# A change to a kernel

A Trainium2 kernel in raw Bass. Each change is traced through the code before it is run; then its result is given, and at the end why.

## The inputs

From the reference program:

~~~python
kernel_name = 'mk_gnn_resnorm_d4_gnn_r64_3ea19b'
~~~

The reference program's inputs, by name, type and shape:

~~~text
x: float32 [100000, 64]
src: int32 [50000]
dst: int32 [50000]
edge_attr_16: float32 [50000, 16]
L0_gnn_W: float32 [64, 64]
L0_gnn_c: float32 [1]
L1_gnn_W1_1: float32 [64, 64]
L1_gnn_W2_1: float32 [64, 64]
L1_gnn_W1_2: float32 [64, 64]
L1_gnn_W2_2: float32 [64, 64]
L2_gnn_W: float32 [64, 256]
L2_gnn_att_src: float32 [1, 4, 64]
L2_gnn_att_dst: float32 [1, 4, 64]
L2_gnn_bias: float32 [64]
L3_gnn_W: float32 [64, 64]
L3_gnn_a: float32 [144, 1]
~~~

## The kernel

This version passes the check below. Parts that the changes do not touch are left out, as marked.

~~~python
import math
from contextlib import ExitStack
import concourse.bass as bass
from concourse import mybir
F32 = mybir.dt.float32
I32 = mybir.dt.int32
BF16 = mybir.dt.bfloat16
F16 = mybir.dt.float16
ALU = mybir.AluOpType
ACT = mybir.ActivationFunctionType
AX = mybir.AxisListType
P = 128
D = 64
# ... lines 14 to 16 left out
GROUP = 8
NODES = P * GROUP
CH = -(-N // NODES)
# ... lines 20 to 38 left out
        self.slot = r % unroll
        self.k = i + r // unroll
def stages(eng, count, unroll, skew, body, tail=0):
    def single(n):
        body(*[Chunk(0, n - s, unroll) if 0 <= n - s < count else None for s in range(skew + 1)])
    first = skew + unroll
    for n in range(first):
        single(n)
    loops = (count - first - tail) // unroll
    with eng.Fori(0, loops) as i:
        for u in range(unroll):
            body(*[Chunk(i, first + u - s, unroll) for s in range(skew + 1)])
    for n in range(first + loops * unroll, count + skew):
        single(n)
class Engine:
    def __init__(self, sem, names):
        self.sem, self.names, self.next = sem, names.split(), 0
    def done(self, instruction, name):
        assert self.names[self.next % len(self.names)] == name, (name, self.names[self.next % len(self.names)])
        self.next += 1
        instruction.then_inc(self.sem, 1)
    def after(self, n, name):
        return n * len(self.names) + self.names.index(name) + 1
# ... lines 62 to 80 left out
            def sb(name, shape, dt):
                return ctx.enter_context(nc.sbuf_tensor(name, shape, dt))
# ... lines 83 to 92 left out
            loaded, split, turn, stored = (sem(f"lay_{x}{s}") for x in ("loaded", "split", "turn", "stored"))
# ... lines 94 to 137 left out
        def sb(label, shape, dt=F32):
            return ctx.enter_context(nc.sbuf_tensor(f"{name}_{label}", shape, dt))
# ... lines 140 to 147 left out
        turned = [ps(f"turned{h}", [W, EDGES]) for h in range(2)]
# ... lines 149 to 156 left out
                def body(c0, c1, c2):
                    if c0:
                        h, k = c0.slot, c0.k
                        sp.wait_ge(scanned[h], k)
                        sp.dma_start(same[:, h, :], g.same_row[s][:, bass.ds(c0.n * EDGES, EDGES)]
                                     .to_broadcast([W, EDGES])).then_inc(same_loaded[h], 16)
# ... lines 163 to 205 left out
                def body(c0, c1, c2):
                    if c1:
                        h, k = c1.slot, c1.k
                        a.wait_ge(unflipped[h], k + 1)
                        a.wait_ge(filed[h], k * 16 * JT)
                        a.activation(out[:, h, :, :].rearrange("p j w -> p (j w)"), back[h][:, :],
                                     ACT.Copy).then_inc(out_ready[h], 1)
# ... lines 213 to 247 left out
        def sb(label, shape, dt=F32):
            return ctx.enter_context(nc.sbuf_tensor(f"su_{label}", shape, dt))
# ... lines 250 to 252 left out
        att = sb("att", [P, 2, HEADS, D])
# ... lines 254 to 263 left out
        const, loaded, pe_done, act_done, dve, pooled = (sem(f"su_{x}") for x in (
            "const", "loaded", "pe", "act", "dve", "pooled"))
# ... lines 266 to 356 left out
                step(v.tensor_scalar(c["clip"], c["1/sqrt"], CLIP, None, ALU.mult))
# ... lines 358 to 363 left out
        def sb(label, shape, dt=F32):
            return ctx.enter_context(nc.sbuf_tensor(f"pr_{label}", shape, dt))
# ... lines 366 to 371 left out
        squares = sb("squares", [P, 2, 2, GROUP, D])
        turned = [ps(f"turned{h}", [P, GROUP // 2 * P]) for h in range(2)]
        prod = [[ps(f"prod{h}{b}", [P, 2, 2, D + 2]) for b in range(2)] for h in range(2)]
        loaded, stored = sem.quad("pr_loaded"), sem.quad("pr_stored")
        turn_dve, turn_act, turn_pe = Engine(sem("pr_dve"), "f0 sum"), Engine(sem("pr_act"), "sqx xt"), Engine(sem("pr_pe"), "turn")
# ... lines 377 to 446 left out
                        a.wait_ge(turn_pe.sem, turn_pe.after(n, "turn"))
# ... lines 448 to 577 left out
        def sb(label, shape, dt=F32):
            return ctx.enter_context(nc.sbuf_tensor(f"pl_{label}", shape, dt))
# ... lines 580 to 583 left out
        loaded, stored, ready = (sem.quad(f"pl_{x}") for x in ("loaded", "stored", "ready"))
# ... lines 585 to 588 left out
                def body(c0, c1, c2):
                    if c0:
                        sp.wait_ge(stored[c0.slot], c0.k * 16)
                        sp.dma_start(flat(y[:, c0.slot, :, :]), chunk_rows(g.Y, c0.n, D)).then_inc(loaded[c0.slot], 16)
                    if c2:
                        sp.wait_ge(ready[c2.slot], c2.k + 1)
                        sp.dma_start(chunk_rows(g.T0, c2.n, D + 2), flat(row[:, c2.slot, :, :])).then_inc(stored[c2.slot], 16)
# ... lines 596 to 606 left out
                        made.done(v.tensor_tensor(t1[:, b, :, :], y[:, h, :, :], per_node("s1").to_broadcast([P, GROUP, D]), ALU.mult), "t1")
# ... lines 608 to 616 left out
def sort_edges(nc, g, src, dst, l3_a, attr, sem):
    ctx = ExitStack()
    with ctx:
        def sb(name, shape, dt):
            return ctx.enter_context(nc.sbuf_tensor(name, shape, dt))
# ... lines 622 to 633 left out
        base = sb("sort_base", [P, 2 * LOW + 2 * HIGH], F32)
        before = sb("sort_before", [P, P], BF16)
# ... lines 636 to 651 left out
        loaded, const, made, dve, counted = (sem(x) for x in (
            "sort_loaded", "sort_const", "sort_made", "sort_dve", "sort_counted"))
# ... lines 654 to 778 left out
        for high in range(2):
# ... lines 780 to 788 left out
            with nc.Block() as block:
                @block.sync
                def _(sp):
                    def body(c0, c1, c2):
                        if c0:
                            h = c0.slot
                            sp.wait_ge(filed[h], c0.k * (16 * PAIRS))
                            for s in range(ORDERS):
                                rows = source[s][bass.ds(c0.n * EDGES, EDGES), :]
                                sp.dma_start(stage[:, h, s, :, :],
                                             rows.rearrange("(t p) k -> p t k", p=P)).then_inc(read[h], 16)
                    stages(sp, EC, 4, 2, body)
                @block.vector
                def _(v):
                    def body(c0, c1, c2):
# ... lines 804 to 815 left out
                        for k in range(PAIRS):
                            tile, s = k // 2, k % 2
                            if c2:
                                h = c2.slot
                                v.wait_ge(summed, c2.n * PAIRS + k + 1)
                                v.tensor_tensor_reduce(
                                    out=junk[:, s, 0:width], in0=ranks[s][:, 0:width], in1=hot_rows(c2, k),
                                    scale=1.0, scalar=0.0, op0=ALU.mult, op1=ALU.add,
# ... lines 824 to 876 left out
def attend_edges(nc, g, name, s, kind, own, others, target, sem):
# ... lines 878 to 885 left out
    with ctx:
        def sb(label, shape, dt=F32):
            return ctx.enter_context(nc.sbuf_tensor(f"{name}_{label}", shape, dt))
        def ps(label, shape):
            return ctx.enter_context(nc.psum_tensor(f"{name}_{label}", shape, F32))
# ... lines 891 to 906 left out
        score_row, top_col, pay_row, spread = ps("score_row", [H, EDGES]), ps("top_col", [P, 2 * JT * H + JT * H]), \
# ... lines 908 to 914 left out
        if kind == "heads":
# ... lines 916 to 922 left out
            share = sb("share", [P, JT, 2, H])
# ... lines 924 to 939 left out
        acc_act = Engine(sem(f"{name}_acc_act"), "twice decay_row decay0 decay1 own" if kind == "heads" else "decay out")
        acc_pe = Engine(sem(f"{name}_acc_pe"), "weight_row decay_row decay0 decay1 pay own wcol" if kind == "heads"
                        else "decay pay back")
# ... lines 943 to 950 left out
        with nc.Block() as block:
            @block.sync
            def _(sp):
                def body(*c):
                    gather, attending, adding, end, scatter = c[0], c[1], c[2], c[-2], c[-1]
                    if gather:
                        n, h = gather.n, gather.slot
                        if not (isinstance(n, int) and n < RING):
                            sp.wait_ge(dve.sem, dve.after(n - RING, "top"))
                        sp.dma_start(pen[:, h, :], g.pen_row[s][:, bass.ds(n * EDGES, EDGES)]
                                     .to_broadcast([H, EDGES])).then_inc(pen_loaded[h], 16)
# ... lines 962 to 994 left out
            def _(v):
# ... lines 996 to 1040 left out
                    def need(engine, step):
                        v.wait_ge(engine.sem, engine.after(n, step))
# ... lines 1043 to 1058 left out
                        dve.done(v.tensor_tensor(tmp[:, 5, :, 0], tmp[:, 4, :, 0], tmp[:, 1, :, 0], ALU.add), "den")
# ... lines 1060 to 1068 left out
                        dve.done(v.tensor_tensor(tmp[:, 0, :, 0], ot[:, :, 0], mi[:, :, 0], ALU.add), "s1")
# ... lines 1070 to 1086 left out
                    def need(engine, step):
                        v.wait_ge(engine.sem, engine.after(n, step))
# ... lines 1089 to 1093 left out
                    dve.done(v.tensor_scalar(tmp[:, 9, :, 0], tmp[:, 9, :, 0], CLIP, None, ALU.min), "clip")
# ... lines 1095 to 1100 left out
                    def need(engine, step):
                        v.wait_ge(engine.sem, engine.after(n, step))
# ... lines 1103 to 1110 left out
                    def need(engine, step):
                        v.wait_ge(engine.sem, engine.after(n, step))
# ... lines 1113 to 1130 left out
                    def need(engine, step):
                        v.wait_ge(engine.sem, engine.after(n, step))
# ... lines 1133 to 1147 left out
                    def need(engine, step):
                        v.wait_ge(engine.sem, engine.after(n, step))
# ... lines 1150 to 1166 left out
                    def need(engine, step):
                        v.wait_ge(engine.sem, engine.after(n, step))
# ... lines 1169 to 1174 left out
                def shares(c):
                    n = c.n
                    def need(engine, step):
                        v.wait_ge(engine.sem, engine.after(n, step))
# ... lines 1179 to 1195 left out
                    v.wait_ge(acc_act.sem, acc_act.after(c.n, "own"))
# ... lines 1197 to 1226 left out
                    def need(engine, step):
                        a.wait_ge(engine.sem, engine.after(n, step))
# ... lines 1229 to 1240 left out
                    def need(engine, step):
                        a.wait_ge(engine.sem, engine.after(n, step))
# ... lines 1243 to 1255 left out
            def _(t):
# ... lines 1257 to 1283 left out
                    def need(engine, step):
                        t.wait_ge(engine.sem, engine.after(c.n, step))
# ... lines 1286 to 1329 left out
                def turn(c):
# ... lines 1331 to 1373 left out
LN1 = "total mean centre"
LN2 = "spread var"
class Norm:
    def __init__(self, g, x, squares, small, v_steps, a_steps, p_steps):
        self.g, self.x, self.squares, self.small = g, x, squares, small
        self.v, self.a, self.p = v_steps, a_steps, p_steps
    def centre(self, v, n, b, before):
        steps, x, s = self.v, self.x[:, b, :, :], self.small[:, b]
        v.wait_ge(steps.sem, steps.after(n, before))
        steps.done(v.tensor_reduce(s[:, 0, :], x, AX.X, ALU.add), "total")
        v.wait_ge(steps.sem, steps.after(n, "total"))
        steps.done(v.tensor_scalar(s[:, 1, :], s[:, 0, :], 1.0 / D, None, ALU.mult), "mean")
        v.wait_ge(steps.sem, steps.after(n, "mean"))
        steps.done(v.tensor_tensor(x, x, s[:, 1, :].unsqueeze(2).to_broadcast([P, GROUP, D]), ALU.subtract), "centre")
    def square(self, a, n, b):
        a.wait_ge(self.v.sem, self.v.after(n, "centre"))
        self.a.done(a.activation(self.squares[:, b, :, :], self.x[:, b, :, :], ACT.Square), "lnsq")
    def spread(self, v, n, b):
        steps, s = self.v, self.small[:, b]
        v.wait_ge(self.a.sem, self.a.after(n, "lnsq"))
        steps.done(v.tensor_reduce(s[:, 2, :], self.squares[:, b, :, :], AX.X, ALU.add), "spread")
        v.wait_ge(steps.sem, steps.after(n, "spread"))
        steps.done(v.tensor_scalar(s[:, 3, :], s[:, 2, :], 1.0 / D, LN_EPS, ALU.mult, ALU.add), "var")
    def rstd(self, gp, n, b):
        gp.wait_ge(self.v.sem, self.v.after(n, "var"))
        self.p.done(gp.tensor_tensor(self.small[:, b, 4, :], self.small[:, b, 3, :], self.g.minus_half[:, :], ALU.pow), "rstd")
    def scaled(self, v, out, b):
        return v.tensor_tensor(out, self.x[:, b, :, :],
                               self.small[:, b, 4, :].unsqueeze(2).to_broadcast([P, GROUP, D]), ALU.mult)
def of_node(g, name, n):
    return g.node[name][:, bass.ds(n, 1), :].rearrange("p a j -> p j a")
def close_layer0(nc, g, x, sem):
    ctx = ExitStack()
    with ctx:
# ... lines 1408 to 1429 stand in the diff
                            sp.wait_ge(late.sem, late.after(c0.n - 4, "y"))
                        if isinstance(c0.n, int) and c0.n == CH - 1:
                            sp.dma_start(flat(xin[0:TAIL, h, :, :]), x[(CH - 1) * NODES:N, :]
                                         .rearrange("(p j) k -> p (j k)", j=GROUP)).then_inc(loaded[h], 16)
# ... lines 1434 to 1451 stand in the diff
                def attention(ch):
                    n, h, b, q = tiles(ch)
                    v.wait_ge(loaded[h], (ch.k + 1) * 32)
                    dve.done(v.tensor_scalar(q[0], att[:, h, :, D], 1e-16, None, ALU.add), "den")
                    v.wait_ge(dve.sem, dve.after(n, "den"))
                    dve.done(v.reciprocal(q[1], q[0]), "rden")
                    v.wait_ge(dve.sem, dve.after(n, "rden"))
                    dve.done(v.tensor_scalar(q[2], q[1], c["sqrt"], None, ALU.mult), "rc")
                    v.wait_ge(dve.sem, dve.after(n, "rc"))
                    dve.done(v.tensor_tensor(z1[:, b, :, :], att[:, h, :, 0:D], per(q[2]), ALU.mult), "att")
                def elu(ch):
                    n, h, b, q = tiles(ch)
                    v.wait_ge(act.sem, act.after(n, "relu"))
                    dve.done(v.scalar_tensor_tensor(out=z1[:, b, :, :], in0=z2[:, b, :, :], scalar=-1.0, in1=z3[:, b, :, :],
                                                    op0=ALU.add, op1=ALU.add), "elu")
                    v.wait_ge(dve.sem, dve.after(n, "elu"))
                    dve.done(v.tensor_scalar(z1[:, b, :, :], z1[:, b, :, :], EPS, None, ALU.add), "z")
                    dve.done(v.tensor_scalar(q[3], att[:, h, :, D + 1], 1.0, None, ALU.max), "dmax")
# ... lines 1470 to 1497 stand in the diff
                    late.done(v.tensor_scalar(q[0], q[13], c["1/sqrt"], None, ALU.mult), "s3")
                    need(late, "s3")
                    late.done(v.tensor_tensor(z3[:, b, :, :], z1[:, b, :, :], per(q[0]), ALU.mult), "hp")
                    need(late, "hp")
                    late.done(v.tensor_tensor(y[:, b, :, :], z3[:, b, :, :], xin[:, h, :, :], ALU.add), "y")
                    norm.centre(v, n, b, "y")
# ... lines 1504 to 1565 stand in the diff
    own, sums, weight = (g.H1, g.A2, g.w_conv2) if last else (g.X1, g.A1, g.w_conv1)
    LOADS = 48 if last else 32
    ctx = ExitStack()
    with ctx:
        def sb(label, shape, dt=F32):
            return ctx.enter_context(nc.sbuf_tensor(f"{name}_{label}", shape, dt))
        def ps(label, shape):
            return ctx.enter_context(nc.psum_tensor(f"{name}_{label}", shape, F32))
# ... lines 1574 to 1577 left out
        turned = [ps(f"turned{i}", [P, 4 * P]) for i in range(2)]
        result = [ps(f"result{b}", [P, GROUP, D]) for b in range(2)]
        out = sb("out", [P, 4, GROUP, D])
        loaded, stored, ready = (sem.quad(f"{name}_{q}") for q in ("loaded", "stored", "ready"))
        sums_dve, turn_act = Engine(sem(f"{name}_sums"), "s u0 u1"), Engine(sem(f"{name}_turn_act"), "t0 t1")
        turn_pe, product_pe = Engine(sem(f"{name}_turn_pe"), "turn"), Engine(sem(f"{name}_product_pe"), "result")
        if last:
            x1 = sb("x1", [P, 4, GROUP, D])
            y, x2, squares = (sb(q, [P, 2, GROUP, D]) for q in ("y", "x2", "squares"))
            small = sb("small", [P, 2, 5, GROUP])
            x2_t = sb("x2_t", [P, 4 * P])
            turned2 = ps("turned2", [P, 4 * P])
            heads = [ps(f"heads{i}", [P, 2, 2, D + 8]) for i in range(2)]
            out2 = sb("out2", [P, 4, GROUP, D + 8])
            centre_dve, centre_act = Engine(sem(f"{name}_centre"), "y " + LN1), Engine(sem(f"{name}_square"), "lnsq")
            norm_dve, rstd_pool = Engine(sem(f"{name}_norm"), LN2 + " x2"), Engine(sem(f"{name}_rstd"), "rstd")
            row_act, heads_pe = Engine(sem(f"{name}_row"), "row x2t"), Engine(sem(f"{name}_heads_pe"), "turn2 heads")
            close_dve = Engine(sem(f"{name}_close"), "b")
            norm1 = Norm(g, y, squares, small, centre_dve, centre_act, rstd_pool)
            norm2 = Norm(g, y, squares, small, norm_dve, centre_act, rstd_pool)
        else:
            degree, rsi = sb("degree", [P, 2, GROUP]), sb("rsi", [P, 4, GROUP])
            out2 = sb("out2", [P, 4, GROUP, D])
# ... lines 1601 to 1605 left out
        with nc.Block() as block:
            @block.sync
            def _(sp):
                def body(*c):
                    if c[0]:
# ... lines 1611 to 1616 left out
                        sp.dma_start(flat(x[:, h, :, :]), chunk_rows(own, n, D)).then_inc(loaded[h], 16)
                        sp.dma_start(flat(a_in[:, h, :, :]), chunk_rows(sums, n, D + 1)).then_inc(loaded[h], 16)
                        if last:
                            sp.dma_start(flat(x1[:, h, :, :]), chunk_rows(g.X1, n, D)).then_inc(loaded[h], 16)
                    if c[-1]:
                        n, h = c[-1].n, c[-1].slot
                        sp.wait_ge(ready[h], c[-1].k + 1)
                        first, second = (g.B2, g.X2) if last else (g.H1, g.G2)
                        sp.dma_start(chunk_rows(first, n, D), flat(out[:, h, :, :])).then_inc(stored[h], 16)
                        sp.dma_start(chunk_rows(second, n, D + 8 if last else D), flat(out2[:, h, :, :])).then_inc(stored[h], 16)
                stages(sp, CH, 4, SKEW, body)
                for h in range(4):
                    sp.wait_ge(stored[h], len(range(h, CH, 4)) * 32)
            @block.vector
# ... lines 1631 to 1644 stand in the diff
                        n, h, b = for_degree.n, for_degree.slot, for_degree.slot % 2
                        v.wait_ge(loaded[h], (for_degree.k + 1) * LOADS)
                        degree_dve.done(v.tensor_scalar(degree[:, b, :], a_in[:, h, :, D], 1.0, None, ALU.max), "dm")
                    if for_sums:
# ... lines 1649 to 1652 left out
                        else:
                            v.wait_ge(rsi_pool.sem, rsi_pool.after(n, "rsi"))
                            v.tensor_copy(of_node(g, "rsi", n), rsi[:, h, :].unsqueeze(2))
                            factor = rsi[:, h, :].unsqueeze(2)
                        sums_dve.done(v.tensor_tensor(s[:, b, :, :], a_in[:, h, :, 0:D], factor.to_broadcast([P, GROUP, D]), ALU.mult), "s")
                        v.wait_ge(sums_dve.sem, sums_dve.after(n, "s"))
                        if not (isinstance(n, int) and n < 2):
# ... lines 1660 to 1665 stand in the diff
                        norm_dve.done(norm2.scaled(v, x2[:, b, :, :], b), "x2")
                    if for_products and last:
                        n, h, b = for_products.n, for_products.slot, for_products.slot % 2
                        v.wait_ge(product_pe.sem, product_pe.after(n, "result"))
# ... lines 1670 to 1673 left out
            def _(te):
                def body(*c):
                    _, for_sums, for_products, for_norm, _ = roles(c)
                    if for_products:
                        n, b = for_products.n, for_products.slot % 2
                        te.wait_ge(turn_act.sem, turn_act.after(n, "t1"))
                        if not last and not (isinstance(n, int) and n < 2):
                            te.wait_ge(relu_act.sem, relu_act.after(n - 2, "relu"))
# ... lines 1682 to 1693 left out
                        te.wait_ge(norm_dve.sem, norm_dve.after(n, "x2"))
# ... lines 1695 to 1713 left out
                        a.wait_ge(product_pe.sem, product_pe.after(n, "result"))
# ... lines 1715 to 1718 left out
                        a.wait_ge(turn_pe.sem, turn_pe.after(n, "turn"))
# ... lines 1720 to 1723 left out
                        a.wait_ge(norm_dve.sem, norm_dve.after(n, "x2"))
# ... lines 1725 to 1732 left out
            def _(gp):
                def body(*c):
                    for_degree, _, for_products, for_norm, for_heads = roles(c)
# ... lines 1736 to 1741 left out
                        gp.wait_ge(relu_act.sem, relu_act.after(n, "relu"))
# ... lines 1743 to 1754 left out
def close_layer2(nc, g, sem):
    ctx = ExitStack()
    with ctx:
        def sb(label, shape, dt=F32):
            return ctx.enter_context(nc.sbuf_tensor(f"c2_{label}", shape, dt))
        def ps(label, shape):
            return ctx.enter_context(nc.psum_tensor(f"c2_{label}", shape, F32))
        base, more = sb("base", [P, 4, GROUP, D]), sb("more", [P, 4, GROUP, D])
        y, x3, squares = (sb(q, [P, 2, GROUP, D]) for q in ("y", "x3", "squares"))
        small = sb("small", [P, 2, 5, GROUP])
        x3_t = sb("x3_t", [P, 4 * P])
        turned = ps("turned", [P, 4 * P])
        scores = ps("scores", [P, GROUP, 2])
        row, pair = sb("row", [P, 4, GROUP, D + 2]), sb("pair", [P, 4, GROUP, 2])
        loaded, stored, ready = (sem.quad(f"c2_{q}") for q in ("loaded", "stored", "ready"))
        centre_dve, square_act = Engine(sem("c2_centre"), "y " + LN1), Engine(sem("c2_square"), "lnsq")
        norm_dve, rstd_pool = Engine(sem("c2_norm"), LN2 + " x3"), Engine(sem("c2_rstd"), "rstd")
        row_act, scores_pe = Engine(sem("c2_row"), "row x3t"), Engine(sem("c2_scores_pe"), "turn scores")
        close_dve = Engine(sem("c2_close"), "pair")
        norm1 = Norm(g, y, squares, small, centre_dve, square_act, rstd_pool)
        norm2 = Norm(g, y, squares, small, norm_dve, square_act, rstd_pool)
        ones_set = sem("c2_ones")
        with nc.Block() as block:
            @block.sync
            def _(sp):
                def body(c0, c1, c2, c3, c4):
                    if c0:
                        n, h = c0.n, c0.slot
                        if not (isinstance(n, int) and n < 4):
                            sp.wait_ge(centre_dve.sem, centre_dve.after(n - 4, "y"))
                        sp.dma_start(flat(base[:, h, :, :]), chunk_rows(g.B2, n, D)).then_inc(loaded[h], 16)
                        sp.dma_start(flat(more[:, h, :, :]), chunk_rows(g.A3, n, D)).then_inc(loaded[h], 16)
                    if c4:
                        n, h = c4.n, c4.slot
                        sp.wait_ge(ready[h], c4.k + 1)
                        sp.dma_start(chunk_rows(g.X3, n, D + 2), flat(row[:, h, :, :])).then_inc(stored[h], 16)
                        sp.dma_start(chunk_rows(g.S3, n, 2), flat(pair[:, h, :, :])).then_inc(stored[h], 16)
                stages(sp, CH, 4, 4, body)
                for h in range(4):
                    sp.wait_ge(stored[h], len(range(h, CH, 4)) * 32)
            @block.vector
            def _(v):
# ... lines 1797 to 1802 stand in the diff
                        v.wait_ge(stored[h], c3.k * 32)
                        v.tensor_copy(row[:, h, :, 0:1], scores[:, :, 1:2])
# ... lines 1805 to 1817 stand in the diff
                        norm_dve.done(norm2.scaled(v, x3[:, b, :, :], b), "x3")
                stages(v, CH, 4, 4, body)
            @block.tensor
            def _(te):
                def body(c0, c1, c2, c3, c4):
                    if c2:
                        n, b = c2.n, c2.slot % 2
                        te.wait_ge(norm_dve.sem, norm_dve.after(n, "x3"))
# ... lines 1826 to 1830 left out
                        if not (isinstance(n, int) and n < 1):
                            te.wait_ge(close_dve.sem, close_dve.after(n - 1, "pair"))
# ... lines 1833 to 1841 left out
                def body(c0, c1, c2, c3, c4):
                    if c1:
                        norm1.square(a, c1.n, c1.slot % 2)
                    if c2:
                        n, h, b = c2.n, c2.slot, c2.slot % 2
                        a.wait_ge(norm_dve.sem, norm_dve.after(n, "x3"))
                        a.wait_ge(stored[h], c2.k * 32)
                        row_act.done(a.activation(row[:, h, :, 1:D + 1], x3[:, b, :, :], ACT.Copy), "row")
                        a.wait_ge(scores_pe.sem, scores_pe.after(n, "turn"))
                        row_act.done(a.activation(x3_t[:, :], turned[:, :], ACT.Copy), "x3t")
# ... lines 1852 to 1854 left out
                def body(c0, c1, c2, c3, c4):
                    if c2:
                        norm2.rstd(gp, c2.n, c2.slot % 2)
                stages(gp, CH, 4, 4, body)
    sem.clear()
def close_layer3(nc, g, out_rows, sem):
    ctx = ExitStack()
    with ctx:
        def sb(label, shape, dt=F32):
            return ctx.enter_context(nc.sbuf_tensor(f"c3_{label}", shape, dt))
        def ps(label, shape):
            return ctx.enter_context(nc.psum_tensor(f"c3_{label}", shape, F32))
        x3, pair = sb("x3", [P, 4, GROUP, D + 2]), sb("pair", [P, 4, GROUP, 2])
        part = sb("part", [P, 4, 2, GROUP, D + 2])
        t = sb("t", [P, 2, 16, GROUP])
        logs = sb("logs", [P, 2, 3, GROUP])
        share = sb("share", [P, 2, 3, GROUP])
        p0, p1, p2, y, squares = (sb(q, [P, 2, GROUP, D]) for q in ("p0", "p1", "p2", "y", "squares"))
        small = sb("small", [P, 2, 5, GROUP])
        pt = sb("pt", [P, 2, 4 * P])
        turned = [ps(f"turned{i}", [P, 4 * P]) for i in range(2)]
        result = [ps(f"result{i}", [P, GROUP, D]) for i in range(2)]
        out = sb("out", [P, 4, GROUP, D])
        loaded, stored, ready = (sem.quad(f"c3_{q}") for q in ("loaded", "stored", "ready"))
        logs_dve, ex_act = Engine(sem("c3_logs"), "l0 loop has none m0 m1 top0 top rise"), Engine(sem("c3_ex"), "ex")
        sum_dve, own_pool = Engine(sem("c3_sum"), "w0 d0 d1 d2 shares q0 q1 q2 r1"), Engine(sem("c3_own"), "own")
        turn_pe, turn_act = Engine(sem("c3_turn_pe"), "turn"), Engine(sem("c3_turn_act"), "pt")
        result_pe, square_act = Engine(sem("c3_result_pe"), "result"), Engine(sem("c3_square"), "lnsq")
        centre_dve, norm_dve = Engine(sem("c3_centre"), "y " + LN1), Engine(sem("c3_norm"), LN2)
        rstd_pool = Engine(sem("c3_rstd"), "rstd")
        norm1 = Norm(g, y, squares, small, centre_dve, square_act, rstd_pool)
        norm2 = Norm(g, y, squares, small, norm_dve, square_act, rstd_pool)
        with nc.Block() as block:
# ... lines 1888 to 1910 left out
            def _(v):
                def scores(ch):
# ... lines 1913 to 1915 left out
                    def need(steps, name):
                        v.wait_ge(steps.sem, steps.after(n, name))
# ... lines 1918 to 1929 left out
                    need(logs_dve, "top0")
                    logs_dve.done(v.tensor_tensor(q[9], q[8], logs[:, b, 2, :], ALU.max), "top")
                    need(logs_dve, "top")
                    logs_dve.done(v.tensor_tensor(logs[:, b, :, :], logs[:, b, :, :], q[9].unsqueeze(1).to_broadcast([P, 3, GROUP]), ALU.subtract), "rise")
                def centre(ch):
                    n, h, b = ch.n, ch.slot, ch.slot % 2
                    v.wait_ge(result_pe.sem, result_pe.after(n, "result"))
                    centre_dve.done(v.tensor_tensor(y[:, b, :, :], result[b][:, :, :], x3[:, h, :, 1:D + 1], ALU.add), "y")
                    norm1.centre(v, n, b, "y")
                def sums(ch):
                    n, h, b = ch.n, ch.slot, ch.slot % 2
                    q = [t[:, b, i, :] for i in range(16)]
                    both = part[:, h, :, :, :]
                    def need(steps, name):
                        v.wait_ge(steps.sem, steps.after(n, name))
                    def of(i):
# ... lines 1946 to 1955 left out
                    sum_dve.done(v.tensor_tensor(share[:, b, :, :], logs[:, b, :, :], q[14].unsqueeze(1).to_broadcast([P, 3, GROUP]), ALU.mult), "shares")
                    need(sum_dve, "shares")
                    sum_dve.done(v.tensor_tensor(p0[:, b, :, :], both[:, 0, :, 0:D], of(0), ALU.mult), "q0")
                    sum_dve.done(v.tensor_tensor(p1[:, b, :, :], both[:, 1, :, 0:D], of(1), ALU.mult), "q1")
                    need(sum_dve, "q1")
                    sum_dve.done(v.tensor_tensor(p0[:, b, :, :], p0[:, b, :, :], p1[:, b, :, :], ALU.add), "q2")
                    need(sum_dve, "q2")
# ... lines 1963 to 1976 stand in the diff
                def body(c0, c1, c2, c3, c4, c5):
                    if c3:
                        n, b = c3.n, c3.slot % 2
                        te.wait_ge(turn_act.sem, turn_act.after(n, "pt"))
# ... lines 1981 to 1985 left out
                    if c2:
                        n, b = c2.n, c2.slot % 2
                        te.wait_ge(sum_dve.sem, sum_dve.after(n, "r1"))
                        for q in range(GROUP // 2):
                            step = te.transpose(turned[b][:, q * P:(q + 1) * P],
                                                p0[:, b, 2 * q:2 * q + 2, :].rearrange("p a d -> p (a d)"), g.ident[:, :])
                        turn_pe.done(step, "turn")
                stages(te, CH, 4, 5, body)
# ... lines 1994 to 2024 stand in the diff
    pass
def gnn_kernel(nc, x, src, dst, edge_attr_16, L0_gnn_W, L0_gnn_c, L1_gnn_W1_1, L1_gnn_W2_1, L1_gnn_W1_2,
               L1_gnn_W2_2, L2_gnn_W, L2_gnn_att_src, L2_gnn_att_dst, L2_gnn_bias, L3_gnn_W, L3_gnn_a, out,
               table=None):
    def dram(name, rows, width, dt=F32):
        if table:
            return table(name, rows, width, dt)
        return nc.dram_tensor(name, (rows, width), dt).ap()
# ... lines 2033 to 2049 left out
    with ctx:
        def sb(name, shape, dt=F32):
            return ctx.enter_context(nc.sbuf_tensor(name, shape, dt))
# ... lines 2053 to 2055 left out
        g.half, g.minus_half = sb("half", [P, GROUP]), sb("minus_half", [P, GROUP])
# ... lines 2057 to 2070 left out
        sem = Semaphores(nc)
# ... lines 2072 to 2090 left out
_OUT = ((N, D), "float32")
def kernel(**inputs):
# ... lines 2093 to 2101 left out
    result = nc.dram_tensor("out_rows", _OUT[0], mybir.dt.from_np(np.dtype(_OUT[1])), kind="ExternalOutput").ap()
    gnn_kernel(nc, *args, result)
    return run_bass_kernel_spmd(nc, [arrays], core_ids=[0]).results[0]["out_rows"]
~~~

## The check

Each version is built for the chip and then run in the instruction-level simulator with its race detector on. The run must end, and the outputs must be finite and agree with the reference within bounds. A version can fail by a data race, a semaphore race, a deadlock, NaN or inf, wrong values, a read of memory that it has not written, or a refusal by the build. The simulator fills memory that was never written with NaN and refuses most reads of bytes that still belong to an earlier tile. The race detector takes semaphore waits and drains, with what follows from them, as order. Queue order serves between TensorE's matmuls and transposes, except in the row-tile case below; on another engine it does not order a compute instruction's write after an earlier compute instruction's read, whatever the distance. It also counts as data races, when nothing orders them, two engines on one PSUM bank and 32-partition quadrant, reads included; two matmuls from different row tiles of one tiling mode into one bank and quadrant; and two Pool instructions in which different Q7 cores both read or both write the same 16 partitions, the cores being counted from each operand's start partition. A wait on an engine's compute instruction covers its earlier compute instructions. Most reads of SBUF or PSUM bytes last written under another tensor's name are refused, padding included.

## Change 1, to the kernel above

~~~diff
--- before.py
+++ after.py
@@ -1408,22 +1408,23 @@
         def sb(label, shape, dt=F32):
             return ctx.enter_context(nc.sbuf_tensor(f"c0_{label}", shape, dt))
         xin, att = sb("x", [P, 4, GROUP, D]), sb("att", [P, 4, GROUP, D + 2])
-        z1, z2, z3, y = (sb(q, [P, 2, GROUP, D]) for q in ("z1", "z2", "z3", "y"))
-        squares = sb("squares", [P, 2, GROUP, D])
-        small, t = sb("small", [P, 2, 5, GROUP]), sb("t", [P, 2, 14, GROUP])
+        z1, z2, z3, y = (sb(q, [P, 4, GROUP, D]) for q in ("z1", "z2", "z3", "y"))
+        squares = sb("squares", [P, 4, GROUP, D])
+        small, t = sb("small", [P, 4, 5, GROUP]), sb("t", [P, 4, 14, GROUP])
         rso = sb("rso", [P, 4, GROUP])
         x1, g1 = sb("x1", [P, 4, GROUP, D]), sb("g1", [P, 4, GROUP, D])
         loaded, stored, ready = (sem.quad(f"c0_{q}") for q in ("loaded", "stored", "ready"))
         c = g.cs
-        dve = Engine(sem("c0_dve"), "den rden rc att elu z dmax z2")
-        late = Engine(sem("c0_late"), "zm zr zf zn zi s1 s2 s3 hp y " + LN1 + " " + LN2 + " rso")
-        act, lact = Engine(sem("c0_act"), "low exp relu sq"), Engine(sem("c0_lact"), "tanh lnsq")
-        gps, lgps = Engine(sem("c0_gps"), "zn0 rso"), Engine(sem("c0_lgps"), "rstd x1")
+        dve, ball = Engine(sem("c0_dve"), "den rden rc att elu z dmax"), Engine(sem("c0_ball"), "z2 zm zr zf zn zi")
+        late = Engine(sem("c0_late"), "s1 s2 s3 hp y " + LN1 + " " + LN2 + " rso")
+        act, ball_act = Engine(sem("c0_act"), "low exp relu sq"), Engine(sem("c0_ball_act"), "tanh")
+        degree_pool, root_pool = Engine(sem("c0_degree_pool"), "rso"), Engine(sem("c0_root_pool"), "zn0")
+        lact, lgps = Engine(sem("c0_lact"), "lnsq"), Engine(sem("c0_lgps"), "rstd x1")
         norm = Norm(g, y, squares, small, late, lact, lgps)
         with nc.Block() as block:
             @block.sync
             def _(sp):
-                def body(c0, c1, c2, c3):
+                def body(c0, c1, c2, c3, c4):
                     if c0:
                         h, k = c0.slot, c0.k
                         if not (isinstance(c0.n, int) and c0.n < 4):
@@ -1434,18 +1435,18 @@
                         else:
                             sp.dma_start(flat(xin[:, h, :, :]), chunk_rows(x, c0.n, D)).then_inc(loaded[h], 16)
                         sp.dma_start(flat(att[:, h, :, :]), chunk_rows(g.A0, c0.n, D + 2)).then_inc(loaded[h], 16)
-                    if c3:
-                        n, h = c3.n, c3.slot
-                        sp.wait_ge(ready[h], c3.k + 1)
+                    if c4:
+                        n, h = c4.n, c4.slot
+                        sp.wait_ge(ready[h], c4.k + 1)
                         sp.dma_start(chunk_rows(g.X1, n, D), flat(x1[:, h, :, :])).then_inc(stored[h], 16)
                         sp.dma_start(chunk_rows(g.G1, n, D), flat(g1[:, h, :, :])).then_inc(stored[h], 16)
-                stages(sp, CH, 4, 3, body, tail=1)
+                stages(sp, CH, 4, 4, body, tail=1)
                 for h in range(4):
                     sp.wait_ge(stored[h], len(range(h, CH, 4)) * 32)
             @block.vector
             def _(v):
                 def tiles(ch):
-                    b = ch.slot % 2
+                    b = ch.slot
                     return ch.n, ch.slot, b, [t[:, b, i, :] for i in range(14)]
                 def per(a):
                     return a.unsqueeze(2).to_broadcast([P, GROUP, D])
@@ -1470,28 +1471,28 @@
                 def norm_of_z(ch):
                     n, h, b, q = tiles(ch)
                     v.wait_ge(act.sem, act.after(n, "sq"))
-                    dve.done(v.tensor_reduce(q[4], z2[:, b, :, :], AX.X, ALU.add), "z2")
+                    ball.done(v.tensor_reduce(q[4], z2[:, b, :, :], AX.X, ALU.add), "z2")
                 def on_ball(ch):
                     n, h, b, q = tiles(ch)
                     def need(steps, name):
                         v.wait_ge(steps.sem, steps.after(n, name))
-                    need(gps, "zn0")
-                    late.done(v.tensor_scalar(q[6], q[5], c["clip"], None, ALU.max), "zm")
-                    need(late, "zm")
-                    late.done(v.reciprocal(q[7], q[6]), "zr")
-                    need(late, "zr")
-                    late.done(v.tensor_scalar(q[8], q[7], c["clip"], None, ALU.mult), "zf")
-                    need(late, "zf")
-                    late.done(v.tensor_tensor(q[9], q[5], q[8], ALU.mult), "zn")
-                    need(late, "zn")
-                    late.done(v.reciprocal(q[10], q[9]), "zi")
+                    need(root_pool, "zn0")
+                    ball.done(v.tensor_scalar(q[6], q[5], c["clip"], None, ALU.max), "zm")
+                    need(ball, "zm")
+                    ball.done(v.reciprocal(q[7], q[6]), "zr")
+                    need(ball, "zr")
+                    ball.done(v.tensor_scalar(q[8], q[7], c["clip"], None, ALU.mult), "zf")
+                    need(ball, "zf")
+                    ball.done(v.tensor_tensor(q[9], q[5], q[8], ALU.mult), "zn")
+                    need(ball, "zn")
+                    ball.done(v.reciprocal(q[10], q[9]), "zi")
                 def residual(ch):
                     n, h, b, q = tiles(ch)
                     def need(steps, name):
                         v.wait_ge(steps.sem, steps.after(n, name))
-                    need(late, "zi")
+                    need(ball, "zi")
                     late.done(v.tensor_tensor(q[12], q[8], q[10], ALU.mult), "s1")
-                    need(lact, "tanh")
+                    need(ball_act, "tanh")
                     need(late, "s1")
                     late.done(v.tensor_tensor(q[13], q[11], q[12], ALU.mult), "s2")
                     need(late, "s2")
@@ -1504,62 +1505,65 @@
                 def close(ch):
                     n, h, b, q = tiles(ch)
                     norm.spread(v, n, b)
-                    v.wait_ge(gps.sem, gps.after(n, "rso"))
+                    v.wait_ge(degree_pool.sem, degree_pool.after(n, "rso"))
                     late.done(v.tensor_copy(of_node(g, "rso", n), rso[:, h, :].unsqueeze(2)), "rso")
-                def body(c0, c1, c2, c3):
-                    if c2:
-                        on_ball(c2)
+                def body(c0, c1, c2, c3, c4):
                     if c1:
                         attention(c1)
                     if c2:
-                        residual(c2)
+                        norm_of_z(c2)
+                    if c3:
+                        residual(c3)
                     if c1:
                         elu(c1)
+                    if c3:
+                        close(c3)
                     if c2:
-                        close(c2)
-                    if c1:
-                        norm_of_z(c1)
-                stages(v, CH, 4, 3, body)
+                        on_ball(c2)
+                stages(v, CH, 4, 4, body)
             @block.scalar
             def _(a):
-                def body(c0, c1, c2, c3):
-                    if c2:
-                        n, b = c2.n, c2.slot % 2
-                        a.wait_ge(late.sem, late.after(n, "zn"))
-                        lact.done(a.activation(t[:, b, 11, :], t[:, b, 9, :], ACT.Tanh, scale=c["sqrt"]), "tanh")
+                def body(c0, c1, c2, c3, c4):
                     if c1:
-                        n, b = c1.n, c1.slot % 2
+                        n, b = c1.n, c1.slot
                         a.wait_ge(dve.sem, dve.after(n, "att"))
                         act.done(a.activation(z3[:, b, :, :], z1[:, b, :, :], ACT.Relu, scale=-1.0), "low")
                         a.wait_ge(act.sem, act.after(n, "low"))
                         act.done(a.activation(z2[:, b, :, :], z3[:, b, :, :], ACT.Exp, scale=-1.0), "exp")
                         a.wait_ge(act.sem, act.after(n, "exp"))
                         act.done(a.activation(z3[:, b, :, :], z1[:, b, :, :], ACT.Relu), "relu")
-                    if c2:
-                        norm.square(a, c2.n, c2.slot % 2)
+                    if c3:
+                        norm.square(a, c3.n, c3.slot)
                     if c1:
-                        n, b = c1.n, c1.slot % 2
+                        n, b = c1.n, c1.slot
                         a.wait_ge(dve.sem, dve.after(n, "z"))
                         act.done(a.activation(z2[:, b, :, :], z1[:, b, :, :], ACT.Square), "sq")
-                stages(a, CH, 4, 3, body)
+                    if c2:
+                        n, b = c2.n, c2.slot
+                        a.wait_ge(ball.sem, ball.after(n, "zn"))
+                        ball_act.done(a.activation(t[:, b, 11, :], t[:, b, 9, :], ACT.Tanh, scale=c["sqrt"]), "tanh")
+                stages(a, CH, 4, 4, body)
             @block.gpsimd
             def _(gp):
-                def body(c0, c1, c2, c3):
-                    if c1:
-                        n, h, b = c1.n, c1.slot, c1.slot % 2
-                        gp.wait_ge(dve.sem, dve.after(n, "z2"))
-                        gps.done(gp.tensor_tensor(t[:, b, 5, :], t[:, b, 4, :], g.half[:, :], ALU.pow), "zn0")
-                        gps.done(gp.tensor_tensor(rso[:, h, :], t[:, b, 3, :], g.minus_half[:, :], ALU.pow), "rso")
+                def body(c0, c1, c2, c3, c4):
                     if c2:
-                        n, h, b = c2.n, c2.slot, c2.slot % 2
-                        norm.rstd(gp, n, b)
+                        n, b = c2.n, c2.slot
+                        gp.wait_ge(ball.sem, ball.after(n, "z2"))
+                        root_pool.done(gp.tensor_tensor(t[:, b, 5, :], t[:, b, 4, :], g.half[:, :], ALU.pow), "zn0")
+                    if c3:
+                        n, h, k = c3.n, c3.slot, c3.k
+                        norm.rstd(gp, n, h)
                         gp.wait_ge(lgps.sem, lgps.after(n, "rstd"))
-                        gp.wait_ge(stored[h], c2.k * 32)
-                        lgps.done(norm.scaled(gp, x1[:, h, :, :], b), "x1")
+                        gp.wait_ge(stored[h], k * 32)
+                        lgps.done(norm.scaled(gp, x1[:, h, :, :], h), "x1")
                         gp.wait_ge(lgps.sem, lgps.after(n, "x1"))
                         gp.tensor_tensor(g1[:, h, :, :], x1[:, h, :, :],
                                          rso[:, h, :].unsqueeze(2).to_broadcast([P, GROUP, D]), ALU.mult).then_inc(ready[h], 1)
-                stages(gp, CH, 4, 3, body)
+                    if c1:
+                        n, b = c1.n, c1.slot
+                        gp.wait_ge(dve.sem, dve.after(n, "dmax"))
+                        degree_pool.done(gp.tensor_tensor(rso[:, b, :], t[:, b, 3, :], g.minus_half[:, :], ALU.pow), "rso")
+                stages(gp, CH, 4, 4, body)
     sem.clear()
 def convolve(nc, g, last, sem):
     name = "v2" if last else "v1"
@@ -1631,14 +1635,6 @@
             def _(v):
                 def body(*c):
                     for_degree, for_sums, for_products, for_norm, for_heads = roles(c)
-                    if for_heads:
-                        n, h, b = for_heads.n, for_heads.slot, for_heads.slot % 2
-                        v.wait_ge(heads_pe.sem, heads_pe.after(n, "heads"))
-                        for i in range(2):
-                            part = heads[i][:, :, :, :].rearrange("p q a k -> p (q a) k")
-                            v.tensor_copy(out2[:, h, 4 * i:4 * i + 4, 0:8], part[:, :, 0:8])
-                            step = v.tensor_tensor(x2[:, b, 4 * i:4 * i + 4, :], x2[:, b, 4 * i:4 * i + 4, :], part[:, :, 8:], ALU.add)
-                        close_dve.done(step, "b")
                     if for_norm:
                         norm2.spread(v, for_norm.n, for_norm.slot % 2)
                     if for_degree:
@@ -1660,6 +1656,14 @@
                             v.wait_ge(turn_pe.sem, turn_pe.after(n - 2, "turn"))
                         sums_dve.done(v.tensor_tensor(both[:, b, :, 0:D], s[:, b, :, :], x[:, h, :, :], ALU.add), "u0")
                         sums_dve.done(v.tensor_tensor(both[:, b, :, D:], s[:, b, :, :], x[:, h, :, :], ALU.mult), "u1")
+                    if for_heads:
+                        n, h, b = for_heads.n, for_heads.slot, for_heads.slot % 2
+                        v.wait_ge(heads_pe.sem, heads_pe.after(n, "heads"))
+                        for i in range(2):
+                            part = heads[i][:, :, :, :].rearrange("p q a k -> p (q a) k")
+                            v.tensor_copy(out2[:, h, 4 * i:4 * i + 4, 0:8], part[:, :, 0:8])
+                            step = v.tensor_tensor(x2[:, b, 4 * i:4 * i + 4, :], x2[:, b, 4 * i:4 * i + 4, :], part[:, :, 8:], ALU.add)
+                        close_dve.done(step, "b")
                     if for_norm:
                         n, b = for_norm.n, for_norm.slot % 2
                         v.wait_ge(rstd_pool.sem, rstd_pool.after(n, "rstd"))
@@ -1797,6 +1801,13 @@
                 v.memset(row[:, :, :, D + 1:], 1.0).then_inc(ones_set, 1)
                 v.wait_ge(ones_set, 1)
                 def body(c0, c1, c2, c3, c4):
+                    if c2:
+                        norm2.spread(v, c2.n, c2.slot % 2)
+                    if c1:
+                        n, h, b = c1.n, c1.slot, c1.slot % 2
+                        v.wait_ge(loaded[h], (c1.k + 1) * 32)
+                        centre_dve.done(v.tensor_tensor(y[:, b, :, :], base[:, h, :, :], more[:, h, :, :], ALU.add), "y")
+                        norm1.centre(v, n, b, "y")
                     if c3:
                         n, h = c3.n, c3.slot
                         v.wait_ge(scores_pe.sem, scores_pe.after(n, "scores"))
@@ -1805,13 +1816,6 @@
                         close_dve.done(v.tensor_copy(pair[:, h, :, :], scores[:, :, :]), "pair")
                         v.wait_ge(close_dve.sem, close_dve.after(n, "pair"))
                         v.sem_inc(ready[h], 1)
-                    if c2:
-                        norm2.spread(v, c2.n, c2.slot % 2)
-                    if c1:
-                        n, h, b = c1.n, c1.slot, c1.slot % 2
-                        v.wait_ge(loaded[h], (c1.k + 1) * 32)
-                        centre_dve.done(v.tensor_tensor(y[:, b, :, :], base[:, h, :, :], more[:, h, :, :], ALU.add), "y")
-                        norm1.centre(v, n, b, "y")
                     if c2:
                         n, b = c2.n, c2.slot % 2
                         v.wait_ge(rstd_pool.sem, rstd_pool.after(n, "rstd"))
@@ -1963,14 +1967,14 @@
                     need(own_pool, "own")
                     sum_dve.done(v.tensor_tensor(p0[:, b, :, :], p0[:, b, :, :], p2[:, b, :, :], ALU.add), "r1")
                 def body(c0, c1, c2, c3, c4, c5):
+                    if c2:
+                        sums(c2)
                     if c4:
                         norm2.spread(v, c4.n, c4.slot % 2)
                     if c1:
                         scores(c1)
                     if c3:
                         centre(c3)
-                    if c2:
-                        sums(c2)
                 stages(v, CH, 4, 5, body)
             @block.tensor
             def _(te):
@@ -1994,31 +1998,31 @@
             @block.scalar
             def _(a):
                 def body(c0, c1, c2, c3, c4, c5):
+                    if c2:
+                        n, b = c2.n, c2.slot % 2
+                        a.wait_ge(turn_pe.sem, turn_pe.after(n, "turn"))
+                        turn_act.done(a.activation(pt[:, b, :], turned[b][:, :], ACT.Copy), "pt")
                     if c1:
                         n, b = c1.n, c1.slot % 2
                         a.wait_ge(logs_dve.sem, logs_dve.after(n, "rise"))
                         ex_act.done(a.activation(logs[:, b, :, :], logs[:, b, :, :], ACT.Exp), "ex")
                     if c3:
                         norm1.square(a, c3.n, c3.slot % 2)
-                    if c2:
-                        n, b = c2.n, c2.slot % 2
-                        a.wait_ge(turn_pe.sem, turn_pe.after(n, "turn"))
-                        turn_act.done(a.activation(pt[:, b, :], turned[b][:, :], ACT.Copy), "pt")
                 stages(a, CH, 4, 5, body)
             @block.gpsimd
             def _(gp):
                 def body(c0, c1, c2, c3, c4, c5):
+                    if c2:
+                        n, h, b = c2.n, c2.slot, c2.slot % 2
+                        gp.wait_ge(sum_dve.sem, sum_dve.after(n, "shares"))
+                        own_pool.done(gp.tensor_tensor(p2[:, b, :, :], x3[:, h, :, 1:D + 1],
+                                                       share[:, b, 2, :].unsqueeze(2).to_broadcast([P, GROUP, D]), ALU.mult), "own")
                     if c4:
                         n, h, b = c4.n, c4.slot, c4.slot % 2
                         norm2.rstd(gp, n, b)
                         gp.wait_ge(rstd_pool.sem, rstd_pool.after(n, "rstd"))
                         gp.wait_ge(stored[h], c4.k * 16)
                         norm2.scaled(gp, out[:, h, :, :], b).then_inc(ready[h], 1)
-                    if c2:
-                        n, h, b = c2.n, c2.slot, c2.slot % 2
-                        gp.wait_ge(sum_dve.sem, sum_dve.after(n, "shares"))
-                        own_pool.done(gp.tensor_tensor(p2[:, b, :, :], x3[:, h, :, 1:D + 1],
-                                                       share[:, b, 2, :].unsqueeze(2).to_broadcast([P, GROUP, D]), ALU.mult), "own")
                 stages(gp, CH, 4, 5, body)
     sem.clear()
 class Bag:
~~~

### Trace

1. The diff, in order.
 - close_layer0 buffers: z1, z2, z3, y, squares, small and t go from 2 to 4 slots, `b = ch.slot`.
 - close_layer0 semaphores: `gps` splits into `degree_pool` and `root_pool`; `ball` and `ball_act` are new; skew 3 becomes 4, stores move to c4.
 - close_layer0 bodies: vector, scalar and gpsimd are reordered; the ball steps run on c2, residual and close on c3.
 - convolve vector: the `for_heads` block (PSUM heads, out2, x2) moves after the sums.
 - close_layer2 vector: spread and centre move ahead of the scores copy.
 - close_layer3 vector: `sums(c2)` moves first.
 - close_layer3 scalar: `pt` moves first. Pool: `own` moves ahead of the c4 block.

2. close_layer0 names. `done` asserts the cyclic order. One vector trip gives dve den, rden, rc, att, elu, z, dmax; ball z2, zm, zr, zf, zn, zi; late s1 to centre, then spread, var, rso. Pool gives zn0; rstd, x1; rso. All match. Skew 4 passes five arguments. Growth is about 21 KiB per partition, spread over many tensors; the total cannot be formed. Three more semaphores are taken.

3. close_layer0 progress. In trip T, vector runs attention(T-1), norm_of_z(T-2), residual(T-3), elu(T-1), close(T-3), on_ball(T-2). norm_of_z needs `sq` from scalar trip T-1. residual needs `tanh`, last on scalar in T-1, fed by `zn` at the end of vector T-1. elu needs `relu`, which precedes scalar's square(T-3), so close gets `lnsq`. on_ball needs `zn0`, first in Pool's trip. Trip 1 has only c0 and c1, trip 2 adds c2, and at trip CH+2 only c3 and c4 remain. No cycle appears.

4. close_layer0 reuse. Does Pool's `rso(n+4)` overwrite rso while g1(n) reads it? Pool writes it in trip n+5, after waiting on `x1` of n+2, which is queued behind g1(n) and covers it. Vector's copy of rso(n) precedes `dmax(n+4)`, on which Pool waits.
 Does vector's y(n+4), trip n+7, meet Pool's x1(n) read of trip n+3? Vector's `need(root_pool, "zn0")` in trip n+6 lies behind that read. At the tail y(CH-1) meets x1(CH-5) of trip CH-2, and vector has waited on zn0(CH-1) of trip CH+1. Column 3 of t is released by `degree_pool` in close, column 4 by zn0, column 9 by `ball_act`. All slots hold.

5. convolve. heads(n) comes from PE's previous trip, and the moved block still precedes x2. The PE reuse of heads through `close_dve` is in lines left out, but "b" still comes before the x2 that PE's norm part waits on. The sums carry their own wait `turn_pe.after(n - 2, "turn")`. x2(n) still follows the heads wait and the wait on rstd(n). The printed lines show nothing lost.

6. close_layer2. centre(n) now writes y[b] in trip n+1 before the scores wait. Its previous reader, x3(n-2), ran on vector at the end of trip n. The check gives vector no queue order for a write after a read, so is there a wait? spread(n-1) runs first and waits `steps.after(n, "spread")` on its own reduce, which is queued behind x3(n-2); that covers it. x3's own write still follows the scores copy and its wait. This one closes.

7. close_layer3 progress. sums(c2) needs ex from scalar trip T-1 and `own`, now first in Pool's trip. PE's turn(c2) needs r1, and scalar's `pt` first in the trip needs turn. result(c3) needs pt of the previous trip. No cycle appears. p0[b] of n is rewritten at trip n+2; PE's read in turn(n-2) is covered by centre(n-2)'s wait on result(n-2) in trip n+1.

8. close_layer3 y, two slots. Vector writes y(n) in trip n+3: `centre_dve.done(v.tensor_tensor(y[:, b, :, :], result[b][:, :, :], ...`. Pool reads y(n-2), the same slot, in `norm2.scaled(gp, out[:, h, :, :], b).then_inc(ready[h], 1)` in trip n+2. What makes vector wait for that read? Of other engines, centre itself waits only on `result_pe`, spread only on `lnsq`. The printed vector wait on Pool is `need(own_pool, "own")` in sums.
 - Old order: Pool trip n+2 ran scaled(n-2), then own(n); sums(n) in vector trip n+2 waited on own(n), covering the read for every n.
 - New order: Pool trip n+2 runs own(n), then scaled(n-2). own(n) no longer covers it. Vector's sums(n+1), first in trip n+3, waits on own(n+1), queued behind scaled(n-2), and so covers it.

9. By hand. n = 2: write y slot 0 in trip 5; sums(3) first in trip 5 waits own(3), behind scaled(0) of Pool trip 4. Ordered. A middle n is the same. Last, n = CH-1: the write is in trip CH+2, where c2 would be CH, outside the count, so `if c2:` skips sums. The newest Pool wait on vector is own(CH-1), in trip CH+1. Pool's trip CH+1 is own(CH-1), rstd(CH-3), scaled(CH-3). The read of y by scaled(CH-3) is after the last instruction vector waited for. CH-1 and CH-3 share a parity, hence a slot.

10. Another path? In trip CH+2 vector runs spread(CH-2), waiting on scalar's lnsq, then centre(CH-1), waiting on PE's result. Scalar's printed waits are turn_pe, rise and centre, none on Pool. PE's result waits on `pt`; lines 1981 to 1985 are left out, and nothing printed points PE at Pool's c4 work. Pool's scaled raises only `ready`, printed for the store; the SP block is left out, but vector has no load left to wait for after chunk CH-1's. The Trainium skill describes the engines as independent and synchronised only through semaphores, so vector may write y while Pool still reads it.

11. Forecast. Values may well come out right, since Pool probably finishes early, but the detector judges order: Pool's read of y(CH-3) and vector's write of y(CH-1) in close_layer3 have nothing between them on any schedule. The other places close. A data race is the expected first failure.

Verdict before the run: it fails with a data race (chance of passing: 6 in 100).

### Result

The version failed with a data race.

~~~text
RaceCondition: Single-core race (core 0)
WRITE(c3_y) without proper synchronization with prior op READ(c3_y) which is Pool instruction #9137, but this WRITE is only synchronized with Pool instructions through #9135.
Prior Instruction I-22671 :  PL TensorTensor wait:S[c3_stored3]>=368 out=[dt.float32@c3_out_set+1536:[[2048, 128], [1, 512]]] in=[dt.float32@c3_y_set+512:[[1024, 128], [1, 512]], dt.float32@c3_small_set+72:[[80, 128], [1, 8], [0, 64]]] op=AluOpType.mult  update:S[c3_ready3]++1
Current Instruction I-22196 : DVE TensorTensor wait:S[c3_result_pe]>=98 out=[dt.float32@c3_y_set+512:[[1024, 128], [1, 512]]] in=[dt.float32@c3_result1_set:[[512, 128], [1, 512]], dt.float32@c3_x3_set+529:[[2112, 128], [66, 8], [1, 64]]] op=AluOpType.add  update:S[c3_centre]++1
~~~

## Trying a fix

Steps 8 to 10 found this. `c3_result_pe>=98` is `centre` of chunk 97, CH-1. The read waits `c3_stored3>=368`, 23 * 16, so it is `scaled` of chunk 95. By order, Pool #9135 is `own(97)`, #9136 `rstd(95)`, #9137 that read.

~~~diff
--- before.py
+++ after.py
@@ -1939,4 +1939,5 @@
                     n, h, b = ch.n, ch.slot, ch.slot % 2
                     v.wait_ge(result_pe.sem, result_pe.after(n, "result"))
+                    v.wait_ge(ready[(h + 2) % 4], ch.k + h // 2)
                     centre_dve.done(v.tensor_tensor(y[:, b, :, :], result[b][:, :, :], x3[:, h, :, 1:D + 1], ALU.add), "y")
                     norm1.centre(v, n, b, "y")
~~~

The wait counts `scaled(n - 2)`: `k + 1` in slots 2 and 3, `k` in slots 0 and 1, zero for the first two chunks. For chunk 97 it is `ready[3]` at 24. It also covers `rstd(95)` before `var(97)` rewrites column 3 of `small`. That Pool work needs only `var` from an earlier vector trip, so no cycle appears, and Pool's increments stay ordered by its `rstd` waits. The left-out SP block is the main remaining risk. Chance of passing: 90 in 100.

The patched version passed the check.

The run confirms the cure: `centre` now waits for the Pool read, and the swapped blocks stay. For middle chunks `need(own_pool, "own")` already gave that order; the last `centre` loses its freedom to overlap `scaled(95)`. The forecast's "needs only `var`" is false: `scaled` also waits in `gp.wait_ge(stored[h], c4.k * 16)`, on a store in the left-out SP block. No run tested `small` alone, nor was the patched version run on a chip.

## Why change 1 failed

The deciding rule is the check's: a wait on an engine's compute instruction covers its earlier compute instructions, not its later ones. Before the change, Pool's trip ran `scaled(n-2)` ahead of `own(n)`, so `need(own_pool, "own")` protected slot reuse for the last chunk too.

The Trainium skill's overview calls unsynchronised access to one memory a real hazard between independent engines. A chip could therefore read chunk 97's values for chunk 95 if Pool lags; not run.

The trace in hindsight. The forecast was right, and steps 8 and 9 decided it.

Step 11 is false in "The other places close". In close_layer3, rstd(CH-3) reads column 3 of `small` after own(CH-1) on Pool, and spread(CH-1) writes `"var"` there in trip CH+3 with no printed wait on Pool between. That pair is likely a second race in the failing version; no run showed it alone. In the patched version the wait on `ready` in centre(CH-1), one trip earlier, covers it, because rstd(CH-3) precedes scaled(CH-3) on Pool.

Step 5 leaned on left-out lines for roles and PE, and step 10 on lines 1981 to 1985 and the SP block. The message settles step 10. The patched version keeps the layer 0, convolve and layer 2 edits, so the check accepts those orders.

To carry over. When two blocks on one engine's queue swap places, list every earlier access that a wait on the block now moved ahead used to cover, and recheck each for the first, the middle and the last trips. The last trips need their own check, because a later iteration's wait no longer runs there.
